# A change to a kernel

A Trainium2 kernel in raw Bass. Each change is traced through the code before it is run; then its result is given, and at the end why.

## The inputs

From the reference program:

~~~python
kernel_name = 'mk_adj_ffn_d1_adj_r2_4bbfc5'
~~~

The reference program's inputs, by name, type and shape:

~~~text
x: float32 [10000, 128]
adj: float32 [10000, 10000]
L0_gnn_item_feat: float32 [10000, 128]
L0_gnn_W_item: float32 [128, 128]
L0_gnn_b_item: float32 [128]
L0_gnn_W_user: float32 [128, 128]
L0_gnn_b_user: float32 [128]
L0_ffn_gate_w: float32 [128, 8]
L0_ffn_gate_b: float32 [8]
L0_ffn_w1: float32 [8, 128, 512]
L0_ffn_b1: float32 [8, 512]
L0_ffn_w2: float32 [8, 512, 128]
L0_ffn_b2: float32 [8, 128]
~~~

## The kernel

This version passes the check below. Parts that the changes do not touch are left out, as marked.

~~~python
from contextlib import ExitStack
import concourse.bass as bass
from concourse import mybir
ALU = mybir.AluOpType
ACT = mybir.ActivationFunctionType
AX = mybir.AxisListType
F32 = mybir.dt.float32
F32R = mybir.dt.float32r
U32 = mybir.dt.uint32
HID = 128
USERS = 10000
ITEMS = 10000
TILES = 4
TP = 125
BLOCK = TILES * TP
BLOCKS = USERS // BLOCK
FULL = ITEMS // 128
REM = ITEMS - FULL * 128
CHUNKS = FULL + 1
SIZES = [7, 6, 7, 6, 7, 6, 7, 6, 7, 6, 7, 7]
GROUPS = len(SIZES)
FIRST = [sum(SIZES[:g]) for g in range(GROUPS)]
GMAX = max(SIZES)
RAW = 3
SPLIT = 2
PER_RAW = GROUPS // RAW
HALF = GROUPS // 2
assert sum(SIZES) == CHUNKS and BLOCKS * BLOCK == USERS
EXPERTS = 8
FF = 512
FC = FF // 128
CAP = -(-5 * USERS // (4 * EXPERTS))
SLOT_P = 98
UNIT = 4 * SLOT_P
UNITS_E = -(-CAP // UNIT)
SLOTS_E = UNITS_E * UNIT
SLOTS = EXPERTS * SLOTS_E
UNITS = EXPERTS * UNITS_E
BODY = 2 * UNITS_E
REC = 132
C_GATE, C_RSTD, C_NB, C_TOK = 128, 129, 130, 131
NO_TOKEN = 16384
DROPPED = 1.0e6
EPS = 1e-5
CLIP = 1.0e4
W2 = FC * HID + FC + 1
COLS = {}
_at = 0
for _name, _n in (("ident", 128), ("tri", TP), ("rev", TILES * EXPERTS), ("tok", TILES), ("w_item", HID),
                  ("w_user", HID), ("b_item", HID), ("gate_w", EXPERTS), ("gate_b", TILES * EXPERTS),
                  ("b_user", 1)):
    COLS[_name] = (_at, _at + _n)
    _at += _n
NCONST = _at
def build(nc, adj_m, adj_r, items_t, x, consts, w1, w2, rec_d, out):
    ctx = ExitStack()
    with ctx:
        def sb(name, shape, dt=F32):
            return ctx.enter_context(nc.sbuf_tensor(name, shape, dt))
        def sem(name):
            return ctx.enter_context(nc.semaphore(name))
        cst = sb("cst", [128, NCONST])
        def const(name, rows=128):
            a, b = COLS[name]
            return cst[0:rows, a:b]
        ident = const("ident")
# ... lines 67 to 74 left out
        xb = sb("xb", [TP, TILES, HID])
        xl = sb("xl", [TP, TILES, HID])
        xlT = sb("xlT", [128, BLOCK])
        sum_a = sb("sum_a", [128, BLOCK])
        gnn = sb("gnn", [128, BLOCK])
        rec = sb("rec", [TP, TILES, REC])
        x2 = sb("x2", [TP, TILES, HID])
        x2T = sb("x2T", [128, BLOCK])
        zeros = sb("zeros", [128, 2 * REC])
# ... lines 84 to 99 left out
        exs = sb("exs", [TP, TILES])
        wmask = sb("wmask", [TP, TILES, EXPERTS])
        best = sb("best", [TP, TILES])
# ... lines 103 to 106 left out
        pos1 = sb("pos1", [TP, TILES])
        drop = sb("drop", [TP, TILES])
        slotf = sb("slotf", [TP, TILES])
        slot = sb("slot", [TP, TILES], U32)
        tok = sb("tok", [TP, TILES])
        wb1 = early[:, 0:2 * FF].rearrange("p (r n) -> p r n", r=2)
        wb2 = early[:, 2 * FF:2 * FF + 2 * W2].rearrange("p (r n) -> p r n", r=2)
        tail_at = [0]
        rawf = raw[:, :, :].rearrange("p r n -> p (r n)")
        def tail(rows, ring, *shape):
            n = 1
            for s in shape:
                n *= s
            a = tail_at[0]
            tail_at[0] += ring * n
            assert tail_at[0] <= RAW * GMAX * BLOCK
            v = rawf[0:rows, a:a + ring * n]
            if len(shape) == 1:
                return v.rearrange("p (r a) -> p r a", r=ring)
            return v.rearrange("p (r a b) -> p r a b", r=ring, a=shape[0])
        hm = tail(128, 2, FC, UNIT)
        recq = tail(SLOT_P, 4, 4, REC)
        x2q = tail(SLOT_P, 2, 4, HID)
        x2qT = tail(128, 2, UNIT)
        yT = tail(128, 2, UNIT)
        y = tail(SLOT_P, 2, 4, HID)
        ypos = tail(SLOT_P, 1, 4 * HID)
        yneg = xl[0:SLOT_P, :, :].rearrange("p j d -> p (j d)").unsqueeze(1)
        ymask = x2[0:SLOT_P, :, :].rearrange("p j d -> p (j d)").unsqueeze(1)
        yout = tail(SLOT_P, 2, 4, HID)
        toki = sb("toki", [SLOT_P, 4, 4], U32)
        bank = [ctx.enter_context(nc.psum_tensor(f"bank{i}", [128, 512], F32)) for i in range(8)]
# ... lines 139 to 142 left out
        ps_mid, ps_in, ps_y, ps_out = bank[0:4], bank[4], bank[5], bank[6]
        consts_loaded = sem("consts_loaded")
        zeros_set = sem("zeros_set")
        x1_stored = sem("x1_stored")
        scattered = sem("scattered")
        rec_free = sem("rec_free")
        set_up = sem("set_up")
# ... lines 150 to 167 left out
        x1_ready = sem("x1_ready")
# ... lines 169 to 178 left out
        slots_ready = sem("slots_ready")
        dve_chain = sem("dve_chain")
        pool_x_chain = sem("pool_x_chain")
        pool_x1_chain = sem("pool_x1_chain")
        weights_loaded = [sem(f"weights_loaded{i}") for i in range(2)]
        recq_loaded = [sem(f"recq_loaded{i}") for i in range(4)]
        x2q_ready = sem("x2q_ready")
        x2q_turned = sem("x2q_turned")
        x2qT_ready = sem("x2qT_ready")
        mid_done = sem("mid_done")
# ... lines 189 to 193 left out
        yout_ready = sem("yout_ready")
# ... lines 195 to 199 left out
            def __init__(self, eng, s, per):
                self.eng, self.s, self.per, self.n, self.base = eng, s, per, 0, 0
            def round(self, r):
                assert self.n in (0, self.per), (self.n, self.per)
                self.n, self.base = 0, r * self.per
            def did(self, ins):
                ins.then_inc(self.s, 1)
                self.n += 1
            def link(self, ins):
                self.did(ins)
                self.eng.wait_ge(self.s, self.base + self.n)
        def blocks(eng, body):
            body(0)
            with eng.Fori(1, BLOCKS) as b:
                body(b)
        def steps(eng, step):
            for k in range(BODY):
                step(0, k, k)
            with eng.Fori(1, UNITS // BODY) as i:
                for k in range(BODY):
                    step(i, k, None)
            for s in range(UNITS, UNITS + 3):
                step(s // BODY, s % BODY, s)
        def has(at, lag):
            return at is None or 0 <= at - lag < UNITS
        def group_cols(g):
            return SIZES[g] * BLOCK
        def stored_by(n):
            return n * 32 + 16
        def loads(b, g):
            extra = 1 if g % RAW == (GROUPS - 1) % RAW else 0
            return (b * (PER_RAW + extra) + g // RAW + 1 + (1 if g == GROUPS - 1 else 0)) * 16
        def wait_on_dve(dve, s, n):
            dve.wait_ge(s, n)
            nc.vector.memset(carrier_dve[:, :], 0.0)
        def wait_on_pool(pool, s, n, cell=0):
            pool.wait_ge(s, n)
            return nc.gpsimd.tensor_tensor(carrier_pool[:, cell:cell + 1], ones[:, 0:1], ones[:, 0:1], ALU.add)
        block = ctx.enter_context(nc.Block())
        @block.sync
        def _(sp):
            x_rows = x.rearrange("(r j) d -> r (j d)", j=TILES)
            out_rows = out.rearrange("(r j) d -> r (j d)", j=TILES)
            parts = ((0, 112), (112, TP))
            def load_items(g):
                if g >= 2:
                    sp.wait_ge(h_product, g - 1)
                a = FIRST[g] * 128
                b = min(a + SIZES[g] * 128, ITEMS)
                sp.dma_start(items[:, g % 2, 0:b - a], items_t[:, a:b]).then_inc(items_loaded[g % 2], 16)
            def load_x(b):
                for lo, hi in parts:
                    sp.dma_start(xb[lo:hi, :, :].rearrange("p j d -> p (j d)"),
                                 x_rows[bass.ds(b * TP + lo, hi - lo), :]).then_inc(x_loaded, 16)
            def body(b):
                first = isinstance(b, int)
                for g in range(GROUPS):
                    if first:
                        load_items(g)
                    if not first or g >= RAW:
                        sp.wait_ge(lo_ready, b * GROUPS + g - RAW + 1)
                    last = g == GROUPS - 1
                    n = (SIZES[g] - last) * BLOCK
                    a = FIRST[g] * BLOCK
                    adj_b = adj_m[b] if first else adj_m[bass.ds(b, 1), :, :].rearrange("o p n -> (o p) n")
                    sp.dma_start(raw[:, g % RAW, 0:n], adj_b[:, a:a + n],
                                 max_dma_last_dim=16384).then_inc(raw_loaded[g % RAW], 16)
                    if last:
                        rem_b = adj_r[b] if first else adj_r[bass.ds(b, 1), :, :].rearrange("o p n -> (o p) n")
                        sp.dma_start(raw[0:REM, g % RAW, n:n + BLOCK], rem_b).then_inc(raw_loaded[g % RAW], 16)
                    if first and g == 3:
                        load_x(b)
                    if first and g == GROUPS - 1:
                        sp.wait_ge(x1_stored, stored_by(0))
                    if not first and g == 6:
                        sp.wait_ge(x1_ready, b)
                        load_x(b)
                        for lo, hi in parts:
                            sp.dma_start(out_rows[bass.ds((b - 1) * TP + lo, hi - lo), :],
                                         rec[lo:hi, :, 0:HID]).then_inc(x1_stored, 16)
            sp.dma_start(cst[:, :], consts).then_inc(consts_loaded, 16)
            blocks(sp, body)
            sp.wait_ge(x1_ready, BLOCKS)
            for lo, hi in parts:
                sp.dma_start(out_rows[(BLOCKS - 1) * TP + lo:(BLOCKS - 1) * TP + hi, :],
                             rec[lo:hi, :, 0:HID]).then_inc(x1_stored, 16)
            def load_weights(e, slot_, wait):
                if wait:
                    sp.wait_ge(yT_ready, (e - 1) * UNITS_E)
                w1_e = w1[bass.ds(e, 1), :, :].rearrange("o p n -> (o p) n")
                w2_e = w2[bass.ds(e, 1), :, :].rearrange("o p n -> (o p) n")
                sp.dma_start(wb1[:, slot_, :], w1_e).then_inc(weights_loaded[slot_], 16)
                sp.dma_start(wb2[:, slot_, :], w2_e).then_inc(weights_loaded[slot_], 16)
            rec_units = rec_d.rearrange("(r j) c -> r (j c)", j=4)
            def load_rec(q, k, wait):
                if wait:
                    sp.wait_ge(yout_ready, q - 3)
                sp.dma_start(recq[:, k % 4, :, :].rearrange("p j c -> p (j c)"),
                             rec_units[bass.ds(q * SLOT_P, SLOT_P), :]).then_inc(recq_loaded[k % 4], 16)
            sp.wait_ge(h_lo_ready, GROUPS)
            load_weights(0, 0, False)
            load_weights(1, 1, False)
            sp.wait_ge(rec_free, BLOCKS + 1)
            for k in range(BODY):
                load_rec(k, k, k >= 4)
            with sp.Fori(1, UNITS // BODY) as i:
                for k in range(BODY):
                    if k % UNITS_E == 2:
                        load_weights(i * 2 + k // UNITS_E, k // UNITS_E, True)
                    load_rec(i * BODY + k, k, True)
            for k in range(2):
                sp.wait_ge(sent[k], UNITS // 2 * 64)
        @block.scalar
        def _(act):
            act.wait_ge(zeros_set, 1)
            act.dma_start(rec_d.rearrange("(p a r) c -> p a (r c)", p=128, r=2),
                          zeros[:, :].unsqueeze(1).broadcast_to([128, SLOTS // 256, 2 * REC])
                          ).then_inc(x1_stored, 16)
            act.wait_ge(consts_loaded, 16)
            def h_high(g):
                act.wait_ge(h_biased, g + 1)
                a, n = FIRST[g] * HID, SIZES[g] * HID
                m = n - HID if g == GROUPS - 1 else n
                last = nc.scalar.copy(h_hi[:, a:a + m], h_raw[:, 0:m])
                if m < n:
                    last = nc.scalar.copy(h_hi[0:REM, a + m:a + n], h_raw[0:REM, m:n])
                last.then_inc(h_hi_ready, 1)
            def high(b, g):
                act.wait_ge(raw_loaded[g % RAW], loads(b, g))
                if not isinstance(b, int) or g >= SPLIT:
                    act.wait_ge(multiplied, b * GROUPS + g - SPLIT + 1)
                m = group_cols(g)
                nc.scalar.copy(a_hi[:, g % SPLIT, 0:m], raw[:, g % RAW, 0:m]).then_inc(hi_ready, 1)
# ... lines 333 to 351 left out
            def normalize_x1(n):
                act.wait_ge(norm_ready, n + 1)
                for j in range(TILES):
                    last = nc.scalar.activation(x2[:, j, :], rec[:, j, 0:HID], ACT.Identity,
                                                scale=rec[:, j, C_RSTD:C_RSTD + 1],
                                                bias=rec[:, j, C_NB:C_NB + 1])
                last.then_inc(x2_ready, 1)
            def take_x2(n):
                act.wait_ge(x2_turned, n + 1)
                nc.scalar.copy(x2T[:, :], ps_x[:, 0:BLOCK]).then_inc(x2T_ready, 1)
            def exps(n):
                act.wait_ge(shifted, n + 1)
                nc.scalar.activation(ex[:, :, :], lgm[:, :, :], ACT.Exp).then_inc(exp_done, 1)
            def body(b):
                first = isinstance(b, int)
                for g in range(GROUPS):
                    if first:
                        h_high(g)
                    high(b, g)
                    if not first:
                        {5: normalize_x1, 7: take_x2, 10: exps}.get(g, lambda n: None)(b - 1)
                    {8: normalize_x, 9: take_a, 10: take_xl}.get(g, lambda b: None)(b)
            blocks(act, body)
            normalize_x1(BLOCKS - 1)
            take_x2(BLOCKS - 1)
            exps(BLOCKS - 1)
            def bias_of(k, lag, col):
                return wb2[:, (k - lag) // UNITS_E % 2, FC * HID + col:FC * HID + col + 1]
            def step(i, k, at):
                s = i * BODY + k
                if has(at, 0):
                    act.wait_ge(x2q_turned, s + 1)
                    if at is None or at >= 2:
                        act.wait_ge(mid_done, (s - 1) * FC)
                    nc.scalar.copy(x2qT[:, k % 2, :], ps_in[:, 0:UNIT]).then_inc(x2qT_ready, 1)
                if has(at, 1):
                    if at is None or at - 1 >= 2:
                        act.wait_ge(y_done, s - 2)
                    for f in range(FC):
                        act.wait_ge(mid_done, (s - 1) * FC + f + 1)
                        nc.scalar.activation(hm[:, (k - 1) % 2, f, :], ps_mid[f][:, 0:UNIT], ACT.Relu,
                                             bias=bias_of(k, 1, f)).then_inc(hm_ready, 1)
                if has(at, 2):
                    act.wait_ge(y_done, s - 1)
                    if at is None or at - 2 >= 2:
                        act.wait_ge(y_turned, s - 3)
                    nc.scalar.activation(yT[:, k % 2, :], ps_y[:, 0:UNIT], ACT.Identity,
                                         bias=bias_of(k, 2, FC)).then_inc(yT_ready, 1)
            steps(act, step)
        @block.vector
        def _(dve):
            v = nc.vector
            chain = Chain(dve, dve_chain, 18)
            rev = const("rev", TP).rearrange("p (j e) -> p j e", j=TILES)
            gate_b = const("gate_b", TP).rearrange("p (j e) -> p j e", j=TILES)
            def each(t):
                return t[:, :].unsqueeze(2).broadcast_to([TP, TILES, EXPERTS])
            def h_bias(g):
                dve.wait_ge(h_product, g + 1)
                if g >= 1:
                    dve.wait_ge(h_lo_ready, g)
                n = SIZES[g]
                m = n - 1 if g == GROUPS - 1 else n
                for c0, c1 in ((0, 4), (4, m)):
                    last = v.tensor_tensor(
                        h_raw[:, c0 * HID:c1 * HID].rearrange("p (c d) -> p c d", d=HID),
                        ps_h[c0 // 4][:, 0:(c1 - c0) * HID].rearrange("p (c d) -> p c d", d=HID),
                        const("b_item").unsqueeze(1).broadcast_to([128, c1 - c0, HID]), ALU.add)
                if m < n:
                    last = v.tensor_tensor(h_raw[0:REM, m * HID:n * HID],
                                           ps_h[1][0:REM, (m - 4) * HID:(n - 4) * HID],
                                           const("b_item", REM), ALU.add)
                last.then_inc(h_biased, 1)
            def h_low(g):
                dve.wait_ge(h_hi_ready, g + 1)
                a, n = FIRST[g] * HID, SIZES[g] * HID
                m = n - HID if g == GROUPS - 1 else n
                last = v.tensor_tensor(h_lo[:, a:a + m], h_raw[:, 0:m], h_hi[:, a:a + m].bitcast(F32), ALU.subtract)
                if m < n:
                    last = v.tensor_tensor(h_lo[0:REM, a + m:a + n], h_raw[0:REM, m:n],
                                           h_hi[0:REM, a + m:a + n].bitcast(F32), ALU.subtract)
                last.then_inc(h_lo_ready, 1)
            def low(b, g):
                dve.wait_ge(hi_ready, b * GROUPS + g + 1)
                m = group_cols(g)
                v.tensor_tensor(a_lo[:, g % SPLIT, 0:m], raw[:, g % RAW, 0:m],
                                a_hi[:, g % SPLIT, 0:m].bitcast(F32), ALU.subtract).then_inc(lo_ready, 1)
# ... lines 439 to 445 left out
            def sum_gnn(n):
                dve.wait_ge(multiplied, (n + 1) * GROUPS)
                dve.wait_ge(a_taken, n + 1)
                v.tensor_tensor(gnn[:, :], acc_b[:, 0:BLOCK], sum_a[:, :], ALU.add).then_inc(gnn_ready, 1)
            def add_x(n):
                chain.round(n)
                dve.wait_ge(gnn_turned, n + 1)
                dve.wait_ge(x1_stored, stored_by(n))
                dve.wait_ge(rec_free, n + 1)
                v.scalar_tensor_tensor(out=rec[:, :, 0:HID],
                                       in0=ps_gnn[0:TP, :].rearrange("p (j d) -> p j d", j=TILES), scalar=0.0,
                                       in1=xb[:, :, :], op0=ALU.max, op1=ALU.add).then_inc(x1_ready, 1)
                dve.wait_ge(x1_ready, n + 1)
                for j in range(TILES):
                    last = v.bn_stats(st[:, j, :], rec[:, j, 0:HID])
                last.then_inc(stats_ready, 1)
            def choose(n):
                dve.wait_ge(logits_done, n + 1)
                chain.link(v.tensor_tensor(lg[:, :, :], ps_logit, gate_b, ALU.add))
                chain.link(v.tensor_reduce(mx[:, :], lg[:, :, :], AX.X, ALU.max))
                v.tensor_tensor(lgm[:, :, :], lg[:, :, :], each(mx), ALU.subtract).then_inc(shifted, 1)
                dve.wait_ge(shifted, n + 1)
                chain.link(v.scalar_tensor_tensor(out=wmask[:, :, :], in0=lgm[:, :, :], scalar=0.0, in1=rev,
                                                  op0=ALU.is_ge, op1=ALU.mult))
                chain.link(v.tensor_reduce(best[:, :], wmask[:, :, :], AX.X, ALU.max))
                chain.link(v.tensor_tensor(oh[:, :, :], rev, each(best), ALU.is_equal))
                chain.did(v.tensor_copy(run[:, 0, :], oh[:, 0, :]))
                chain.link(v.tensor_tensor(run[:, 1, :], oh[:, 0, :], oh[:, 1, :], ALU.add))
                chain.link(v.tensor_tensor(run[:, 2, :], run[:, 1, :], oh[:, 2, :], ALU.add))
                v.tensor_tensor(run[:, 3, :], run[:, 2, :], oh[:, 3, :], ALU.add).then_inc(run_ready, 1)
            def assign(n):
                dve.wait_ge(count_done, n + 1)
                dve.wait_ge(run_ready, n + 1)
                chain.link(v.tensor_tensor(place[:, :, :], run[:, :, :],
                                           ps_count.unsqueeze(1).broadcast_to([TP, TILES, EXPERTS]), ALU.add))
                chain.link(v.tensor_tensor(placed[:, :, :], place[:, :, :], oh[:, :, :], ALU.mult))
                chain.link(v.tensor_reduce(pos1[:, :], placed[:, :, :], AX.X, ALU.add))
                chain.did(v.tensor_scalar(drop[:, :], pos1[:, :], float(CAP), DROPPED, ALU.is_gt, ALU.mult))
                chain.did(v.scalar_tensor_tensor(out=slotf[:, :], in0=best[:, :], scalar=-float(SLOTS_E),
                                                 in1=pos1[:, :], op0=ALU.mult, op1=ALU.add))
                chain.did(v.tensor_tensor(counts[:, :], counts[:, :], run[:, 3, :], ALU.add))
                dve.wait_ge(exp_done, n + 1)
                chain.did(v.tensor_reduce(exs[:, :], ex[:, :, :], AX.X, ALU.add))
                chain.link(v.tensor_copy(rec[:, :, C_TOK:C_TOK + 1], tok[:, :].unsqueeze(2)))
                chain.did(v.reciprocal(rec[:, :, C_GATE:C_GATE + 1], exs[:, :].unsqueeze(2)))
                chain.did(v.tensor_scalar(tok[:, :], tok[:, :], float(BLOCK), None, ALU.add))
                v.scalar_tensor_tensor(out=slot[:, :], in0=slotf[:, :], scalar=float(SLOTS - 1),
                                       in1=drop[:, :], op0=ALU.add, op1=ALU.add).then_inc(slots_ready, 1)
            def body(b):
                first = isinstance(b, int)
                for g in range(GROUPS):
                    if first:
                        h_bias(g)
                        h_low(g)
                    low(b, g)
                    if not first:
                        {1: sum_gnn, 3: add_x, 9: choose, 11: assign}.get(g, lambda n: None)(b - 1)
                    if g == 6:
                        x_statistics(b)
            v.memset(zeros[:, :], 0.0).then_inc(zeros_set, 1)
            v.memset(rec[:, :, :], 0.0).then_inc(rec_free, 1)
            v.memset(ones[:, :], 1.0).then_inc(set_up, 1)
            v.memset(counts[:, :], 0.0).then_inc(set_up, 1)
            v.memset(neghalf[:, :], -0.5).then_inc(set_up, 1)
            v.memset(quarters[:, :], 0.25).then_inc(set_up, 1)
            dve.wait_ge(consts_loaded, 16)
            v.tensor_copy(tok[:, :], const("tok", TP)).then_inc(set_up, 1)
            dve.wait_ge(set_up, 5)
            blocks(dve, body)
            for stage in (sum_gnn, add_x, choose, assign):
                stage(BLOCKS - 1)
            def step(i, k, at):
                s = i * BODY + k
                if has(at, 0):
                    r = k % 4
                    dve.wait_ge(recq_loaded[r], (i * (BODY // 4) + k // 4 + 1) * 16)
                    if at is None or at >= 2:
                        dve.wait_ge(x2q_turned, s - 1)
                    for j in range(4):
                        last = v.tensor_scalar(x2q[:, k % 2, j, :], recq[:, r, j, 0:HID],
                                               recq[:, r, j, C_RSTD:C_RSTD + 1], recq[:, r, j, C_NB:C_NB + 1],
                                               ALU.mult, ALU.add)
                    last.then_inc(x2q_ready, 1)
                    if at is None or at >= 4:
                        dve.wait_ge(sent[k % 2], (i * (BODY // 2) + k // 2 - 1) * 64)
                    v.tensor_scalar(toki[:, r, :].unsqueeze(2), recq[:, r, :, C_TOK:C_TOK + 1],
                                    float(NO_TOKEN), None, ALU.add).then_inc(toki_ready, 1)
                if has(at, 3):
                    u, r = (k - 3) % 2, (k - 3) % 4
                    dve.wait_ge(y_turned, s - 2)
                    if at is None or at - 3 >= 2:
                        dve.wait_ge(yout_ready, s - 4)
                    yf = y[:, u, :, :].rearrange("p j d -> p (j d)")
                    v.tensor_tensor(y[:, u, :, :], ps_out[0:SLOT_P, :].rearrange("p (j d) -> p j d", j=4),
                                    recq[:, r, :, C_GATE:C_GATE + 1].broadcast_to([SLOT_P, 4, HID]),
                                    ALU.mult).then_inc(y_gated, 1)
                    dve.wait_ge(y_gated, s - 2)
                    v.tensor_scalar(ypos[:, 0, :], yf, 0.0, CLIP, ALU.max, ALU.min)
                    v.tensor_scalar(yneg[:, 0, :], yf, 0.0, -CLIP, ALU.min, ALU.max)
                    v.tensor_scalar(ymask[:, 0, :].bitcast(U32), yf, 0.0, 0.0, ALU.mult,
                                    ALU.not_equal).then_inc(y_parts, 1)
                    dve.wait_ge(y_parts, (s - 3) * 2 + 1)
                    v.tensor_tensor(ypos[:, 0, :], ypos[:, 0, :], yneg[:, 0, :], ALU.add).then_inc(y_parts, 1)
                    wait_on_dve(dve, y_parts, (s - 2) * 2)
                    v.copy_predicated(yf, ymask[:, 0, :].bitcast(U32), ypos[:, 0, :]).then_inc(y_ready, 1)
            steps(dve, step)
        @block.gpsimd
        def _(pool):
            p = nc.gpsimd
            def norm(sums, w, rstd, nb, chain, done):
                def cell(k):
                    return w[:, :, k:k + 1]
# ... lines 558 to 570 left out
            def norm_x(b):
                x_chain.round(b)
                if not isinstance(b, int):
                    pool.wait_ge(xl_ready, b)
                pool.wait_ge(x_stats, b + 1)
                norm(xst, xw, xrs[:, :].unsqueeze(2), xnb[:, :].unsqueeze(2), x_chain, x_norm)
            def norm_x1(n):
                x1_chain.round(n)
                pool.wait_ge(stats_ready, n + 1)
                norm(st, w, rec[:, :, C_RSTD:C_RSTD + 1], rec[:, :, C_NB:C_NB + 1], x1_chain, norm_ready)
            def scatter(n):
                wait_on_pool(pool, slots_ready, n + 1)
                for j in range(TILES):
                    p.indirect_dma_start(rec_d, bass.IndirectOffsetOnAxis(ap=slot[:, j:j + 1], axis=0),
                                         rec[:, j, :], None, bounds_check=SLOTS - 1,
                                         oob_is_err=False).then_inc(scattered, 16)
                wait_on_pool(pool, scattered, (n + 1) * (TILES * 16), 1).then_inc(rec_free, 1)
            pool.wait_ge(set_up, 5)
            norm_x(0)
            pool.wait_ge(x1_stored, stored_by(0))
            with pool.Fori(1, BLOCKS) as b:
                norm_x1(b - 1)
                norm_x(b)
                scatter(b - 1)
            norm_x1(BLOCKS - 1)
            scatter(BLOCKS - 1)
            pool.wait_ge(x1_stored, stored_by(BLOCKS))
            def step(i, k, at):
                s = i * BODY + k
                if has(at, 3):
                    u, r = (k - 3) % 2, (k - 3) % 4
                    pool.wait_ge(y_ready, s - 2)
                    if at is None or at - 3 >= 2:
                        pool.wait_ge(sent[u], (i * (BODY // 2) + (k - 3) // 2) * 64)
                    p.tensor_tensor(yout[:, u, :, :], y[:, u, :, :], recq[:, r, :, 0:HID],
                                    ALU.add).then_inc(yout_ready, 1)
                    pool.wait_ge(toki_ready, s - 2)
                    wait_on_pool(pool, yout_ready, s - 2, 2)
                    for j in range(4):
                        p.indirect_dma_start(out, bass.IndirectOffsetOnAxis(ap=toki[:, r, j:j + 1], axis=0),
                                             yout[:, u, j, :], None, bounds_check=USERS - 1,
                                             oob_is_err=False).then_inc(sent[u], 16)
            steps(pool, step)
        @block.tensor
        def _(pe):
            def h_chunks(g):
                pe.wait_ge(items_loaded[g % 2], 16 * (g // 2 + 1))
                if g >= 1:
                    pe.wait_ge(h_biased, g)
                for c in range(SIZES[g]):
                    m = REM if FIRST[g] + c == FULL else 128
                    last = nc.tensor.matmul(ps_h[c // 4][0:m, (c % 4) * HID:(c % 4 + 1) * HID],
                                            items[:, g % 2, c * 128:c * 128 + m], const("w_item"),
                                            start=True, stop=True)
                last.then_inc(h_product, 1)
# ... lines 626 to 657 left out
            def users(b):
                pe.wait_ge(xlT_ready, b + 1)
                nc.tensor.matmul(acc_b[:, 0:BLOCK], const("w_user"), xlT[:, :], start=False, stop=False)
# ... lines 661 to 678 left out
            def count(n):
                pe.wait_ge(run_ready, n + 1)
                nc.tensor.matmul(ps_count, const("tri", TP), run[:, 3, :], start=True, stop=False)
                nc.tensor.matmul(ps_count, ones[:, :], counts[:, :], start=False, stop=True).then_inc(count_done, 1)
            def body(b):
                first = isinstance(b, int)
                for g in range(GROUPS):
                    if first:
                        h_chunks(g)
                    group(b, g)
                    if not first:
                        {1: turn_gnn, 5: turn_x2, 7: logits, 9: count}.get(g, lambda n: None)(b - 1)
                    {8: turn_x, 10: users}.get(g, lambda b: None)(b)
            pe.wait_ge(consts_loaded, 16)
            pe.wait_ge(set_up, 5)
            blocks(pe, body)
            for stage in (turn_gnn, turn_x2, logits, count):
                stage(BLOCKS - 1)
            def step(i, k, at):
                s = i * BODY + k
                if has(at, 0):
                    pe.wait_ge(x2q_ready, s + 1)
                    if at is None or at >= 1:
                        pe.wait_ge(x2qT_ready, s)
                    for j in range(4):
                        last = nc.tensor.transpose(ps_in[:, j * SLOT_P:(j + 1) * SLOT_P], x2q[:, k % 2, j, :],
                                                   ident[0:SLOT_P, 0:SLOT_P])
                    last.then_inc(x2q_turned, 1)
                if has(at, 3):
                    pe.wait_ge(yT_ready, s - 2)
                    if at is None or at >= 4:
                        pe.wait_ge(y_gated, s - 3)
                    for j in range(4):
                        last = nc.tensor.transpose(ps_out[0:SLOT_P, j * HID:(j + 1) * HID],
                                                   yT[:, (k - 3) % 2, j * SLOT_P:(j + 1) * SLOT_P], ident)
                    last.then_inc(y_turned, 1)
                if has(at, 1):
                    w = (k - 1) // UNITS_E % 2
                    pe.wait_ge(weights_loaded[w], (i + (k - 1) // BODY + 1) * 32)
                    pe.wait_ge(x2qT_ready, s)
                    for f in range(FC):
                        if at is None or at >= 2:
                            pe.wait_ge(hm_ready, (s - 2) * FC + f + 1)
                        nc.tensor.matmul(ps_mid[f][:, 0:UNIT], wb1[:, w, f * 128:(f + 1) * 128],
                                         x2qT[:, (k - 1) % 2, :], start=True, stop=True).then_inc(mid_done, 1)
                if has(at, 2):
                    w = (k - 2) // UNITS_E % 2
                    pe.wait_ge(hm_ready, (s - 1) * FC)
                    if at is None or at >= 3:
                        pe.wait_ge(yT_ready, s - 2)
                    for f in range(FC):
                        last = nc.tensor.matmul(ps_y[:, 0:UNIT], wb2[:, w, f * HID:(f + 1) * HID],
                                                hm[:, (k - 2) % 2, f, :], start=(f == 0), stop=(f == FC - 1))
                    last.then_inc(y_done, 1)
            steps(pe, step)
def kernel(x, adj, L0_gnn_item_feat, L0_gnn_W_item, L0_gnn_b_item, L0_gnn_W_user, L0_gnn_b_user,
# ... lines 735 to 743 left out
    consts = np.zeros((128, NCONST), np.float32)
    def put(name, a):
        lo, hi = COLS[name]
        consts[:a.shape[0], lo:hi] = a
    q = np.arange(TP)
    put("ident", np.eye(128, dtype=np.float32))
    put("tri", (q[:, None] < q[None, :]).astype(np.float32))
    put("rev", np.tile((EXPERTS - np.arange(EXPERTS)).astype(np.float32), (TP, TILES)))
    put("tok", (q[:, None] * TILES + np.arange(TILES)[None, :] - NO_TOKEN).astype(np.float32))
    put("w_item", np.asarray(L0_gnn_W_item).T)
    put("w_user", np.asarray(L0_gnn_W_user).T)
    put("b_item", np.tile(np.asarray(L0_gnn_b_item), (128, 1)))
    put("gate_w", np.asarray(L0_ffn_gate_w))
    put("gate_b", np.tile(np.asarray(L0_ffn_gate_b), (TP, TILES)))
# ... lines 758 to 771 left out
    aps = [nc.dram_tensor(name, a.shape, mybir.dt.from_np(a.dtype), kind="ExternalInput").ap()
           for name, a in arrays.items()]
    rec_d = nc.dram_tensor("records", (SLOTS, REC), F32, kind="Internal").ap()
    out = nc.dram_tensor("out", (USERS, HID), F32, kind="ExternalOutput").ap()
# ... lines 776 to 779 left out
~~~

## The check

Each version is built for the chip and then run in the instruction-level simulator with its race detector on. The run must end, and the outputs must be finite and agree with the reference within bounds. A version can fail by a data race, a semaphore race, a deadlock, NaN or inf, wrong values, a read of memory that it has not written, or a refusal by the build. The simulator fills memory that was never written with NaN and refuses most reads of bytes that still belong to an earlier tile.

## Change 1, to the kernel above

~~~diff
--- before.py
+++ after.py
@@ -40,13 +40,13 @@
 REC = 132
 C_GATE, C_RSTD, C_NB, C_TOK = 128, 129, 130, 131
 NO_TOKEN = 16384
-DROPPED = 1.0e6
+BEYOND = 1.0e6
 EPS = 1e-5
 CLIP = 1.0e4
 W2 = FC * HID + FC + 1
 COLS = {}
 _at = 0
-for _name, _n in (("ident", 128), ("tri", TP), ("rev", TILES * EXPERTS), ("tok", TILES), ("w_item", HID),
+for _name, _n in (("ident", 128), ("tri", TP), ("rev", TILES * EXPERTS), ("tok", 2 * TILES), ("w_item", HID),
                   ("w_user", HID), ("b_item", HID), ("gate_w", EXPERTS), ("gate_b", TILES * EXPERTS),
                   ("b_user", 1)):
     COLS[_name] = (_at, _at + _n)
@@ -108,7 +108,10 @@
         drop = sb("drop", [TP, TILES])
         slotf = sb("slotf", [TP, TILES])
         slot = sb("slot", [TP, TILES], U32)
-        tok = sb("tok", [TP, TILES])
+        tok = sb("tok", [TP, 2, TILES])
+        kept_out = sb("kept_out", [TP, TILES], U32)
+        over = sb("over", [TP, TILES])
+        base = sb("base", [TP, TILES])
         wb1 = early[:, 0:2 * FF].rearrange("p (r n) -> p r n", r=2)
         wb2 = early[:, 2 * FF:2 * FF + 2 * W2].rearrange("p (r n) -> p r n", r=2)
         tail_at = [0]
@@ -125,12 +128,12 @@
                 return v.rearrange("p (r a) -> p r a", r=ring)
             return v.rearrange("p (r a b) -> p r a b", r=ring, a=shape[0])
         hm = tail(128, 2, FC, UNIT)
-        recq = tail(SLOT_P, 4, 4, REC)
+        recq = tail(SLOT_P, BODY, 4, REC)
         x2q = tail(SLOT_P, 2, 4, HID)
-        x2qT = tail(128, 2, UNIT)
-        yT = tail(128, 2, UNIT)
+        x2qT = [t[:, 0:UNIT] for t in (sum_a, gnn)]
+        yT = [t[:, 0:UNIT] for t in (x2T, xlT)]
         y = tail(SLOT_P, 2, 4, HID)
-        ypos = tail(SLOT_P, 1, 4 * HID)
+        ypos = xb[0:SLOT_P, :, :].rearrange("p j d -> p (j d)").unsqueeze(1)
         yneg = xl[0:SLOT_P, :, :].rearrange("p j d -> p (j d)").unsqueeze(1)
         ymask = x2[0:SLOT_P, :, :].rearrange("p j d -> p (j d)").unsqueeze(1)
         yout = tail(SLOT_P, 2, 4, HID)
@@ -143,7 +146,7 @@
         ps_mid, ps_in, ps_y, ps_out = bank[0:4], bank[4], bank[5], bank[6]
         consts_loaded = sem("consts_loaded")
         zeros_set = sem("zeros_set")
-        x1_stored = sem("x1_stored")
+        cleared = sem("cleared")
         scattered = sem("scattered")
         rec_free = sem("rec_free")
         set_up = sem("set_up")
@@ -181,7 +184,7 @@
         pool_x_chain = sem("pool_x_chain")
         pool_x1_chain = sem("pool_x1_chain")
         weights_loaded = [sem(f"weights_loaded{i}") for i in range(2)]
-        recq_loaded = [sem(f"recq_loaded{i}") for i in range(4)]
+        recq_loaded = [sem(f"recq_loaded{i}") for i in range(BODY)]
         x2q_ready = sem("x2q_ready")
         x2q_turned = sem("x2q_turned")
         x2qT_ready = sem("x2qT_ready")
@@ -224,8 +227,6 @@
             return at is None or 0 <= at - lag < UNITS
         def group_cols(g):
             return SIZES[g] * BLOCK
-        def stored_by(n):
-            return n * 32 + 16
         def loads(b, g):
             extra = 1 if g % RAW == (GROUPS - 1) % RAW else 0
             return (b * (PER_RAW + extra) + g // RAW + 1 + (1 if g == GROUPS - 1 else 0)) * 16
@@ -239,7 +240,6 @@
         @block.sync
         def _(sp):
             x_rows = x.rearrange("(r j) d -> r (j d)", j=TILES)
-            out_rows = out.rearrange("(r j) d -> r (j d)", j=TILES)
             parts = ((0, 112), (112, TP))
             def load_items(g):
                 if g >= 2:
@@ -254,8 +254,8 @@
             def body(b):
                 first = isinstance(b, int)
                 for g in range(GROUPS):
-                    if first:
-                        load_items(g)
+                    if first and g + 1 < GROUPS:
+                        load_items(g + 1)
                     if not first or g >= RAW:
                         sp.wait_ge(lo_ready, b * GROUPS + g - RAW + 1)
                     last = g == GROUPS - 1
@@ -269,20 +269,12 @@
                         sp.dma_start(raw[0:REM, g % RAW, n:n + BLOCK], rem_b).then_inc(raw_loaded[g % RAW], 16)
                     if first and g == 3:
                         load_x(b)
-                    if first and g == GROUPS - 1:
-                        sp.wait_ge(x1_stored, stored_by(0))
                     if not first and g == 6:
                         sp.wait_ge(x1_ready, b)
                         load_x(b)
-                        for lo, hi in parts:
-                            sp.dma_start(out_rows[bass.ds((b - 1) * TP + lo, hi - lo), :],
-                                         rec[lo:hi, :, 0:HID]).then_inc(x1_stored, 16)
             sp.dma_start(cst[:, :], consts).then_inc(consts_loaded, 16)
+            load_items(0)
             blocks(sp, body)
-            sp.wait_ge(x1_ready, BLOCKS)
-            for lo, hi in parts:
-                sp.dma_start(out_rows[(BLOCKS - 1) * TP + lo:(BLOCKS - 1) * TP + hi, :],
-                             rec[lo:hi, :, 0:HID]).then_inc(x1_stored, 16)
             def load_weights(e, slot_, wait):
                 if wait:
                     sp.wait_ge(yT_ready, (e - 1) * UNITS_E)
@@ -293,28 +285,26 @@
             rec_units = rec_d.rearrange("(r j) c -> r (j c)", j=4)
             def load_rec(q, k, wait):
                 if wait:
-                    sp.wait_ge(yout_ready, q - 3)
-                sp.dma_start(recq[:, k % 4, :, :].rearrange("p j c -> p (j c)"),
-                             rec_units[bass.ds(q * SLOT_P, SLOT_P), :]).then_inc(recq_loaded[k % 4], 16)
+                    sp.wait_ge(yout_ready, q - BODY + 1)
+                sp.dma_start(recq[:, k, :, :].rearrange("p j c -> p (j c)"),
+                             rec_units[bass.ds(q * SLOT_P, SLOT_P), :]).then_inc(recq_loaded[k], 16)
             sp.wait_ge(h_lo_ready, GROUPS)
             load_weights(0, 0, False)
             load_weights(1, 1, False)
             sp.wait_ge(rec_free, BLOCKS + 1)
             for k in range(BODY):
-                load_rec(k, k, k >= 4)
+                load_rec(k, k, False)
             with sp.Fori(1, UNITS // BODY) as i:
                 for k in range(BODY):
                     if k % UNITS_E == 2:
                         load_weights(i * 2 + k // UNITS_E, k // UNITS_E, True)
                     load_rec(i * BODY + k, k, True)
+            sp.wait_ge(scattered, BLOCKS * TILES * 32)
             for k in range(2):
                 sp.wait_ge(sent[k], UNITS // 2 * 64)
         @block.scalar
         def _(act):
             act.wait_ge(zeros_set, 1)
-            act.dma_start(rec_d.rearrange("(p a r) c -> p a (r c)", p=128, r=2),
-                          zeros[:, :].unsqueeze(1).broadcast_to([128, SLOTS // 256, 2 * REC])
-                          ).then_inc(x1_stored, 16)
             act.wait_ge(consts_loaded, 16)
             def h_high(g):
                 act.wait_ge(h_biased, g + 1)
@@ -365,12 +355,17 @@
             def body(b):
                 first = isinstance(b, int)
                 for g in range(GROUPS):
-                    if first:
-                        h_high(g)
                     high(b, g)
+                    if first and g + 1 < GROUPS:
+                        h_high(g + 1)
+                    if first and g == 3:
+                        act.dma_start(rec_d.rearrange("(p a r) c -> p a (r c)", p=128, r=2),
+                                      zeros[:, :].unsqueeze(1).broadcast_to([128, SLOTS // 256, 2 * REC])
+                                      ).then_inc(cleared, 16)
                     if not first:
                         {5: normalize_x1, 7: take_x2, 10: exps}.get(g, lambda n: None)(b - 1)
                     {8: normalize_x, 9: take_a, 10: take_xl}.get(g, lambda b: None)(b)
+            h_high(0)
             blocks(act, body)
             normalize_x1(BLOCKS - 1)
             take_x2(BLOCKS - 1)
@@ -383,7 +378,7 @@
                     act.wait_ge(x2q_turned, s + 1)
                     if at is None or at >= 2:
                         act.wait_ge(mid_done, (s - 1) * FC)
-                    nc.scalar.copy(x2qT[:, k % 2, :], ps_in[:, 0:UNIT]).then_inc(x2qT_ready, 1)
+                    nc.scalar.copy(x2qT[k % 2], ps_in[:, 0:UNIT]).then_inc(x2qT_ready, 1)
                 if has(at, 1):
                     if at is None or at - 1 >= 2:
                         act.wait_ge(y_done, s - 2)
@@ -395,13 +390,13 @@
                     act.wait_ge(y_done, s - 1)
                     if at is None or at - 2 >= 2:
                         act.wait_ge(y_turned, s - 3)
-                    nc.scalar.activation(yT[:, k % 2, :], ps_y[:, 0:UNIT], ACT.Identity,
+                    nc.scalar.activation(yT[k % 2], ps_y[:, 0:UNIT], ACT.Identity,
                                          bias=bias_of(k, 2, FC)).then_inc(yT_ready, 1)
             steps(act, step)
         @block.vector
         def _(dve):
             v = nc.vector
-            chain = Chain(dve, dve_chain, 18)
+            chain = Chain(dve, dve_chain, 21)
             rev = const("rev", TP).rearrange("p (j e) -> p j e", j=TILES)
             gate_b = const("gate_b", TP).rearrange("p (j e) -> p j e", j=TILES)
             def each(t):
@@ -450,7 +445,6 @@
             def add_x(n):
                 chain.round(n)
                 dve.wait_ge(gnn_turned, n + 1)
-                dve.wait_ge(x1_stored, stored_by(n))
                 dve.wait_ge(rec_free, n + 1)
                 v.scalar_tensor_tensor(out=rec[:, :, 0:HID],
                                        in0=ps_gnn[0:TP, :].rearrange("p (j d) -> p j d", j=TILES), scalar=0.0,
@@ -462,6 +456,7 @@
             def choose(n):
                 dve.wait_ge(logits_done, n + 1)
                 chain.link(v.tensor_tensor(lg[:, :, :], ps_logit, gate_b, ALU.add))
+                chain.did(v.tensor_scalar(tok[:, :, :], tok[:, :, :], float(BLOCK), None, ALU.add))
                 chain.link(v.tensor_reduce(mx[:, :], lg[:, :, :], AX.X, ALU.max))
                 v.tensor_tensor(lgm[:, :, :], lg[:, :, :], each(mx), ALU.subtract).then_inc(shifted, 1)
                 dve.wait_ge(shifted, n + 1)
@@ -480,24 +475,29 @@
                                            ps_count.unsqueeze(1).broadcast_to([TP, TILES, EXPERTS]), ALU.add))
                 chain.link(v.tensor_tensor(placed[:, :, :], place[:, :, :], oh[:, :, :], ALU.mult))
                 chain.link(v.tensor_reduce(pos1[:, :], placed[:, :, :], AX.X, ALU.add))
-                chain.did(v.tensor_scalar(drop[:, :], pos1[:, :], float(CAP), DROPPED, ALU.is_gt, ALU.mult))
-                chain.did(v.scalar_tensor_tensor(out=slotf[:, :], in0=best[:, :], scalar=-float(SLOTS_E),
-                                                 in1=pos1[:, :], op0=ALU.mult, op1=ALU.add))
+                chain.did(v.tensor_scalar(over[:, :], pos1[:, :], float(CAP), None, ALU.is_gt))
+                chain.did(v.tensor_scalar(base[:, :], best[:, :], -float(SLOTS_E), float(SLOTS - 1),
+                                          ALU.mult, ALU.add))
                 chain.did(v.tensor_tensor(counts[:, :], counts[:, :], run[:, 3, :], ALU.add))
                 dve.wait_ge(exp_done, n + 1)
                 chain.did(v.tensor_reduce(exs[:, :], ex[:, :, :], AX.X, ALU.add))
-                chain.link(v.tensor_copy(rec[:, :, C_TOK:C_TOK + 1], tok[:, :].unsqueeze(2)))
-                chain.did(v.reciprocal(rec[:, :, C_GATE:C_GATE + 1], exs[:, :].unsqueeze(2)))
-                chain.did(v.tensor_scalar(tok[:, :], tok[:, :], float(BLOCK), None, ALU.add))
-                v.scalar_tensor_tensor(out=slot[:, :], in0=slotf[:, :], scalar=float(SLOTS - 1),
-                                       in1=drop[:, :], op0=ALU.add, op1=ALU.add).then_inc(slots_ready, 1)
+                chain.link(v.tensor_copy(rec[:, :, C_TOK:C_TOK + 1], tok[:, 0, :].unsqueeze(2)))
+                chain.did(v.scalar_tensor_tensor(out=drop[:, :], in0=pos1[:, :], scalar=0.5, in1=over[:, :],
+                                                 op0=ALU.is_lt, op1=ALU.max))
+                chain.did(v.tensor_tensor(slotf[:, :], base[:, :], pos1[:, :], ALU.add))
+                chain.link(v.reciprocal(rec[:, :, C_GATE:C_GATE + 1], exs[:, :].unsqueeze(2)))
+                chain.did(v.scalar_tensor_tensor(out=kept_out[:, :], in0=drop[:, :], scalar=-BEYOND,
+                                                 in1=tok[:, 1, :], op0=ALU.mult, op1=ALU.add))
+                v.scalar_tensor_tensor(out=slot[:, :], in0=drop[:, :], scalar=BEYOND,
+                                       in1=slotf[:, :], op0=ALU.mult, op1=ALU.add).then_inc(slots_ready, 1)
             def body(b):
                 first = isinstance(b, int)
                 for g in range(GROUPS):
-                    if first:
-                        h_bias(g)
-                        h_low(g)
+                    if first and g + 1 < GROUPS:
+                        h_bias(g + 1)
                     low(b, g)
+                    if first and g + 1 < GROUPS:
+                        h_low(g + 1)
                     if not first:
                         {1: sum_gnn, 3: add_x, 9: choose, 11: assign}.get(g, lambda n: None)(b - 1)
                     if g == 6:
@@ -509,29 +509,30 @@
             v.memset(neghalf[:, :], -0.5).then_inc(set_up, 1)
             v.memset(quarters[:, :], 0.25).then_inc(set_up, 1)
             dve.wait_ge(consts_loaded, 16)
-            v.tensor_copy(tok[:, :], const("tok", TP)).then_inc(set_up, 1)
+            v.tensor_copy(tok[:, :, :].rearrange("p a j -> p (a j)"), const("tok", TP)).then_inc(set_up, 1)
             dve.wait_ge(set_up, 5)
+            h_bias(0)
+            h_low(0)
             blocks(dve, body)
             for stage in (sum_gnn, add_x, choose, assign):
                 stage(BLOCKS - 1)
             def step(i, k, at):
                 s = i * BODY + k
                 if has(at, 0):
-                    r = k % 4
-                    dve.wait_ge(recq_loaded[r], (i * (BODY // 4) + k // 4 + 1) * 16)
+                    dve.wait_ge(recq_loaded[k], (i + 1) * 16)
                     if at is None or at >= 2:
                         dve.wait_ge(x2q_turned, s - 1)
                     for j in range(4):
-                        last = v.tensor_scalar(x2q[:, k % 2, j, :], recq[:, r, j, 0:HID],
-                                               recq[:, r, j, C_RSTD:C_RSTD + 1], recq[:, r, j, C_NB:C_NB + 1],
+                        last = v.tensor_scalar(x2q[:, k % 2, j, :], recq[:, k, j, 0:HID],
+                                               recq[:, k, j, C_RSTD:C_RSTD + 1], recq[:, k, j, C_NB:C_NB + 1],
                                                ALU.mult, ALU.add)
                     last.then_inc(x2q_ready, 1)
                     if at is None or at >= 4:
                         dve.wait_ge(sent[k % 2], (i * (BODY // 2) + k // 2 - 1) * 64)
-                    v.tensor_scalar(toki[:, r, :].unsqueeze(2), recq[:, r, :, C_TOK:C_TOK + 1],
+                    v.tensor_scalar(toki[:, k % 4, :].unsqueeze(2), recq[:, k, :, C_TOK:C_TOK + 1],
                                     float(NO_TOKEN), None, ALU.add).then_inc(toki_ready, 1)
                 if has(at, 3):
-                    u, r = (k - 3) % 2, (k - 3) % 4
+                    u, r = (k - 3) % 2, (k - 3) % BODY
                     dve.wait_ge(y_turned, s - 2)
                     if at is None or at - 3 >= 2:
                         dve.wait_ge(yout_ready, s - 4)
@@ -584,21 +585,23 @@
                     p.indirect_dma_start(rec_d, bass.IndirectOffsetOnAxis(ap=slot[:, j:j + 1], axis=0),
                                          rec[:, j, :], None, bounds_check=SLOTS - 1,
                                          oob_is_err=False).then_inc(scattered, 16)
-                wait_on_pool(pool, scattered, (n + 1) * (TILES * 16), 1).then_inc(rec_free, 1)
+                    p.indirect_dma_start(out, bass.IndirectOffsetOnAxis(ap=kept_out[:, j:j + 1], axis=0),
+                                         rec[:, j, 0:HID], None, bounds_check=USERS - 1,
+                                         oob_is_err=False).then_inc(scattered, 16)
+                wait_on_pool(pool, scattered, (n + 1) * (TILES * 32), 1).then_inc(rec_free, 1)
             pool.wait_ge(set_up, 5)
             norm_x(0)
-            pool.wait_ge(x1_stored, stored_by(0))
+            pool.wait_ge(cleared, 16)
             with pool.Fori(1, BLOCKS) as b:
                 norm_x1(b - 1)
                 norm_x(b)
                 scatter(b - 1)
             norm_x1(BLOCKS - 1)
             scatter(BLOCKS - 1)
-            pool.wait_ge(x1_stored, stored_by(BLOCKS))
             def step(i, k, at):
                 s = i * BODY + k
                 if has(at, 3):
-                    u, r = (k - 3) % 2, (k - 3) % 4
+                    u, r = (k - 3) % 2, (k - 3) % BODY
                     pool.wait_ge(y_ready, s - 2)
                     if at is None or at - 3 >= 2:
                         pool.wait_ge(sent[u], (i * (BODY // 2) + (k - 3) // 2) * 64)
@@ -607,7 +610,7 @@
                     pool.wait_ge(toki_ready, s - 2)
                     wait_on_pool(pool, yout_ready, s - 2, 2)
                     for j in range(4):
-                        p.indirect_dma_start(out, bass.IndirectOffsetOnAxis(ap=toki[:, r, j:j + 1], axis=0),
+                        p.indirect_dma_start(out, bass.IndirectOffsetOnAxis(ap=toki[:, (k - 3) % 4, j:j + 1], axis=0),
                                              yout[:, u, j, :], None, bounds_check=USERS - 1,
                                              oob_is_err=False).then_inc(sent[u], 16)
             steps(pool, step)
@@ -683,14 +686,15 @@
             def body(b):
                 first = isinstance(b, int)
                 for g in range(GROUPS):
-                    if first:
-                        h_chunks(g)
+                    if first and g + 1 < GROUPS:
+                        h_chunks(g + 1)
                     group(b, g)
                     if not first:
                         {1: turn_gnn, 5: turn_x2, 7: logits, 9: count}.get(g, lambda n: None)(b - 1)
                     {8: turn_x, 10: users}.get(g, lambda b: None)(b)
             pe.wait_ge(consts_loaded, 16)
             pe.wait_ge(set_up, 5)
+            h_chunks(0)
             blocks(pe, body)
             for stage in (turn_gnn, turn_x2, logits, count):
                 stage(BLOCKS - 1)
@@ -710,7 +714,7 @@
                         pe.wait_ge(y_gated, s - 3)
                     for j in range(4):
                         last = nc.tensor.transpose(ps_out[0:SLOT_P, j * HID:(j + 1) * HID],
-                                                   yT[:, (k - 3) % 2, j * SLOT_P:(j + 1) * SLOT_P], ident)
+                                                   yT[(k - 3) % 2][:, j * SLOT_P:(j + 1) * SLOT_P], ident)
                     last.then_inc(y_turned, 1)
                 if has(at, 1):
                     w = (k - 1) // UNITS_E % 2
@@ -720,7 +724,7 @@
                         if at is None or at >= 2:
                             pe.wait_ge(hm_ready, (s - 2) * FC + f + 1)
                         nc.tensor.matmul(ps_mid[f][:, 0:UNIT], wb1[:, w, f * 128:(f + 1) * 128],
-                                         x2qT[:, (k - 1) % 2, :], start=True, stop=True).then_inc(mid_done, 1)
+                                         x2qT[(k - 1) % 2], start=True, stop=True).then_inc(mid_done, 1)
                 if has(at, 2):
                     w = (k - 2) // UNITS_E % 2
                     pe.wait_ge(hm_ready, (s - 1) * FC)
@@ -749,7 +753,8 @@
     put("ident", np.eye(128, dtype=np.float32))
     put("tri", (q[:, None] < q[None, :]).astype(np.float32))
     put("rev", np.tile((EXPERTS - np.arange(EXPERTS)).astype(np.float32), (TP, TILES)))
-    put("tok", (q[:, None] * TILES + np.arange(TILES)[None, :] - NO_TOKEN).astype(np.float32))
+    tok = q[:, None] * TILES + np.arange(TILES)[None, :] - BLOCK
+    put("tok", np.concatenate([tok - NO_TOKEN, tok + BEYOND], axis=1).astype(np.float32))
     put("w_item", np.asarray(L0_gnn_W_item).T)
     put("w_user", np.asarray(L0_gnn_W_user).T)
     put("b_item", np.tile(np.asarray(L0_gnn_b_item), (128, 1)))
~~~

### Trace

1. The diff, hunk by hunk.
 - Constants: `DROPPED` becomes `BEYOND`; const `tok` widens from 4 to 8 columns.
 - SBUF: `tok` is `[TP, 2, TILES]`; `kept_out` (U32), `over` and `base` are new.
 - Tail: `recq` ring 4 to 8; `x2qT` on `sum_a`/`gnn`; `yT` on `x2T`/`xlT`; `ypos` on `xb`.
 - Semaphores: `x1_stored` out, `cleared` in; `recq_loaded` is 8 long.
 - SP: item loads one group ahead; the x1 stores to `out` are removed; `load_rec` is 8 deep; a final `scattered` wait.
 - ACT: the clear of `rec_d` moves to block 0, g=3; `h_high` runs one group ahead.
 - DVE: chain 18 to 21; the `tok` add moves to `choose`; slot arithmetic is rewritten; `h_bias`/`h_low` run ahead.
 - Pool: a second indirect DMA per j, into `out`; counts are 32 per tile.
 - PE: `h_chunks` runs ahead; operands are renamed.
 - Host: the `tok` table.

2. Derived sizes: CAP=1563, UNIT=392, UNITS_E=4, SLOTS_E=1568, SLOTS=12544, UNITS=32, BODY=8, three symbolic trips (i=1..3), drain steps s=32..34.

3. Does the tail fit `RAW * GMAX * BLOCK` = 10500 words? hm 3136, recq 8·4·132=4224 (7360), x2q 1024 (8384), y 1024 (9408), yout 1024 (10432). The assert holds. The new SBUF tensors add under 100 bytes a partition.

4. Chain count. `choose`: lg, tok, mx, wmask, best, oh, run0, run1, run2 = 9. `assign`: place, placed, pos1, over, base, counts, exs, C_TOK, drop, slotf, reciprocal, kept_out = 12. The sum 21 matches `Chain(dve, dve_chain, 21)`, so the assert in `round` and the base r·21 agree.

5. Are there stale reads on DVE? The Trainium skill warns that a Vector read after write on the same engine needs a wait. `drop` reads `over` and `pos1`: the linked C_TOK copy waits for every earlier increment, over, base and exs included. `slotf` reads `base` behind the same link. `kept_out` and `slot` read `drop` and `slotf`, which the linked reciprocal covers. The `tok` add is covered by the `mx` link before C_TOK reads it. Every producer has a link between it and its reader.

6. Does Pool see `kept_out` complete? It is only `did`, and the next DVE instruction, `slot`, raises `slots_ready`. The Vector queue is strict FIFO and the increment fires on completion of the later instruction. Before the change the reciprocal into `rec` stood in the same place. `wait_on_pool(pool, slots_ready, n + 1)` precedes the DMAs.

7. Values. Host `tok` starts at q·4+j−500, and `choose(n)` adds 500 before `assign(n)`, so block 0 sees q·4+j and block 19 sees 9500 more. Half 0 carries −16384, which `toki` restores with +16384; zeroed slots give 16384, out of bounds. Half 1 is token+1e6, below 2^24 and exact. Kept: drop=0, `kept_out` ≥ 1e6 is skipped. Dropped: 1e6+token−1e6 = token. `slot` for expert 0: −1568·8+12543+pos1 = pos1−1, as before; dropped adds 1e6. Every token is either kept, and written by the last phase, or dropped, and written here. Both outcomes cover all 10000 rows of `out`.

8. The removed waits. `x1_stored` gave four things.
 - Clear before scatter: now `pool.wait_ge(cleared, 16)` before the loop.
 - `rec` not overwritten while the store reads it: `add_x(n)` still waits `rec_free` n+1; rec_free is 1 from the memset plus one per finished scatter, and the scatter waits for 128·(n+1), both DMAs of each j.
 - `out` stores before the final scatter: the last `scattered` wait precedes Pool's `steps`.
 - SP's g=11 wait protected the stores only.
 `xb` reload still waits `x1_ready` b. The end wait 20·4·32=2560 equals 20·8·16.

9. Could `kept_out` or `slot` be overwritten while a DMA reads it? `assign(n+1)` follows `add_x(n+1)`, which waits `rec_free` n+2. No.

10. The moved clear: `zeros` is a buffer of its own, ACT waited `zeros_set` earlier, and ACT issues it after `high(0,3)`. Pool needs it only before its loop; nothing at g≤3 on ACT depends on Pool's loop. SP reads `rec_d` only after `rec_free` 21, downstream of `cleared`.

11. Does running ahead deadlock? Trip 0: SP loads items 0, 1, raw 0; PE chunks(0); DVE bias(0); ACT h_high(0); DVE h_low(0). Then PE chunks(1) waits `h_biased` 1, met; DVE bias(1) waits `h_product` 2 and `h_lo_ready` 1; ACT high(0) then h_high(1); DVE low(0) waits hi_ready 1, then h_low(1) waits h_hi_ready 2. At trip 3 SP's `load_items(4)` waits `h_product` 3, which is chunks(2), on PE after group 0, whose raw is loaded. At trip 10 chunks(11), bias(11), high(10), h_high(11), low(10), h_low(11) advance in that order; trip 11 adds none. The increments still total 12, as `h_lo_ready` GROUPS needs. No cycle appears. `group` is left out.

12. Hazards there: bias(g+1) overwrites `h_raw` after `h_lo_ready` g+1; h_low(g) itself waited for ACT's h_hi. chunks(g+1) overwrite `ps_h` after `h_biased` g+1. Items slot (g+1)%2 waits for chunks(g−1). The bank map is left out; `turn_x` fills about 500 columns while chunks(9) formerly ran between it and `take_xl`, so `ps_x` cannot be `ps_h`. The bank risk stays small.

13. The renamed operands. ACT's first write to `sum_a` waits `x2q_turned` 1, which is behind PE's turn_gnn(19), hence DVE's read of `sum_a`. `gnn`, `x2T` and `xlT` were read by PE earlier in its own order; ACT writes them after `x2q_turned` or `y_done`. `ypos` on `xb` is written by DVE after y_turned, downstream of every ACT reader. All are F32 with at least 392 columns; `xb` gives 512. The parity (k−3)%2 matches.

14. The deeper `recq`: load q waits `yout_ready` q−7, so unit q−8 is finished; q=8 waits 1, q=31 waits 24. DVE waits `recq_loaded[k]` (i+1)·16, one DMA per slot per trip. The drain at s=32 uses r=5, unit 29; toki slot 29%4=1 equals (0−3)%4=1. The raw bytes under `recq` were last read before `slots_ready` 20, behind `rec_free` 21. Weight loads at i=1,k=2 wait yT_ready 4, already reachable.

15. Weighing: no failing place was found. The riskiest new access is the second scatter, from `rec` through `kept_out` into `out`; `slots_ready` orders its index, and `wait_on_pool(pool, scattered, (n + 1) * (TILES * 32), 1)` closes its end. Left-out lines and the unseen bank map keep some doubt. The forecast is a pass.

Verdict before the run: it passes the check (chance of passing: 88 in 100).

### Result

The version passed the check.

## Why change 1 passed

A near version failed with a data race:

~~~text
RaceCondition: Single-core race (core 0)
WRITE(tok) without proper synchronization with prior op READ(tok) which is DVE instruction #105, but this WRITE is only synchronized with DVE instructions through #104.
Prior Instruction I-1180 : DVE TensorScalarPtr wait:S[dve_chain]>=R[DVE_tmp_1177] out=[dt.uint32@kept_out_set:[[4, 125], [1, 4]]] in=[dt.float32@drop_set:[[4, 125], [1, 4]], -1000000, dt.float32@tok_set+4:[[8, 125], [1, 4]]] op0=AluOpType.mult reverse0=False op1=AluOpType.add reverse1=False apply_transpose=False is_tensor_scalar_addr=False is_scalar_tensor_tensor=True is_tensor_tensor_scan=False negate_second_output=False  update:S[dve_chain]++1
[cut]
~~~

From that version to this one:

~~~diff
--- before.py
+++ after.py
@@ -457,4 +457,5 @@
                 dve.wait_ge(logits_done, n + 1)
                 chain.link(v.tensor_tensor(lg[:, :, :], ps_logit, gate_b, ALU.add))
+                chain.did(v.tensor_scalar(tok[:, :, :], tok[:, :, :], float(BLOCK), None, ALU.add))
                 chain.link(v.tensor_reduce(mx[:, :], lg[:, :, :], AX.X, ALU.max))
                 v.tensor_tensor(lgm[:, :, :], lg[:, :, :], each(mx), ALU.subtract).then_inc(shifted, 1)
@@ -490,5 +491,4 @@
                 v.scalar_tensor_tensor(out=slot[:, :], in0=drop[:, :], scalar=BEYOND,
                                        in1=slotf[:, :], op0=ALU.mult, op1=ALU.add).then_inc(slots_ready, 1)
-                chain.link(v.tensor_scalar(tok[:, :, :], tok[:, :, :], float(BLOCK), None, ALU.add))
             def body(b):
                 first = isinstance(b, int)
@@ -754,5 +754,5 @@
     put("tri", (q[:, None] < q[None, :]).astype(np.float32))
     put("rev", np.tile((EXPERTS - np.arange(EXPERTS)).astype(np.float32), (TP, TILES)))
-    tok = q[:, None] * TILES + np.arange(TILES)[None, :]
+    tok = q[:, None] * TILES + np.arange(TILES)[None, :] - BLOCK
     put("tok", np.concatenate([tok - NO_TOKEN, tok + BEYOND], axis=1).astype(np.float32))
     put("w_item", np.asarray(L0_gnn_W_item).T)
~~~

The riskiest new order is a write after read on `tok`. `kept_out` now reads `tok[:, 1, :]` near the end of `assign`, and `tok` is rewritten once a block.

In the near version the rewrite followed `slot`. The last chain wait before it was the link on the reciprocal, which precedes `kept_out`. The message says this: the `tok` write is synchronized "through #104" while I-1180, #105, the `kept_out` instruction, reads `tok_set+4`.

Here the rewrite stands in `choose` behind `chain.link(v.tensor_tensor(lg[:, :, :], ps_logit, gate_b, ALU.add))`. In round n that link waits for 21n + 1. Rounds before n give exactly 21n increments, the previous `kept_out` among them, so its read is finished. The following `mx` link, at 21n + 3, covers the new value before `C_TOK` and `kept_out` read it.

The kernel before the change was safe because its only `tok` reader besides the add itself, the `C_TOK` copy, was linked before the add.

The deciding rule, that a DVE write needs a wait or an explicit drain covering an earlier DVE read of the same bytes, comes from the message. The Trainium skill measures only same-engine read-after-write. Whether the near version would corrupt data on a chip is not run.

The trace in hindsight. The forecast was right. No step tested the deciding order: step 5 followed `tok` only from the add to `C_TOK`, not from the previous `kept_out` read to the add. Step 4's count of 21 supplies the base that closes it.

Step 5, "Every producer has a link between it and its reader", is false: `lgm` goes through `dve.wait_ge(shifted, n + 1)` and `run[:, 3, :]` through `run_ready`. Step 6, "stood in the same place", is false: the `tok` add stood between the reciprocal and `slot`.

Step 12 rested on left-out lines and a guess about `ps_x`; steps 11 and 13 rested partly on left-out lines. The pass settles the look-ahead and bank doubts for the checker only.

To carry over. When a Vector instruction gains a read of a buffer that is updated in place each round, check that a wait before the update covers, directly or through another engine's waits, that reader's own increment or a later Vector compute instruction's, not only the increments before it, or that an explicit drain stands between.
